# A change to a kernel

A Trainium2 kernel in raw Bass. Each change is traced through the code before it is run; then its result is given, and at the end why.

## The inputs

From the reference program:

~~~python
kernel_name = 'mk_gps_d2_gnn_r16_1bb50b'
~~~

The reference program's inputs, by name, type and shape:

~~~text
x: float32 [3125, 256]
src: int32 [100000]
dst: int32 [100000]
L0_gnn_W: float32 [256, 256]
L0_gnn_att_src: float32 [4, 64]
L0_gnn_att_dst: float32 [4, 64]
L0_gnn_bias: float32 [256]
L0_mix_ln1_g: float32 [256]
L0_mix_ln1_b: float32 [256]
L0_mix_Wx: float32 [256, 256]
L0_mix_bx: float32 [256]
L0_mix_Wq: float32 [32, 4]
L0_mix_Wk: float32 [32, 4]
L0_mix_Wv: float32 [32, 32]
L0_mix_Wo: float32 [256, 256]
L0_mix_bo: float32 [256]
L0_mix_ln2_g: float32 [256]
L0_mix_ln2_b: float32 [256]
L0_mix_W1: float32 [256, 1024]
L0_mix_b1: float32 [1024]
L0_mix_W2: float32 [1024, 256]
L0_mix_b2: float32 [256]
L0_ffn_Wr: float32 [256, 8]
L0_ffn_br: float32 [8]
L0_ffn_ln_g: float32 [8, 256]
L0_ffn_ln_b: float32 [8, 256]
L0_ffn_W1: float32 [8, 256, 1024]
L0_ffn_b1: float32 [8, 1024]
L0_ffn_W2: float32 [8, 1024, 256]
L0_ffn_b2: float32 [8, 256]
L1_gnn_W1: float32 [256, 512]
L1_gnn_a_src1: float32 [4, 128]
L1_gnn_a_dst1: float32 [4, 128]
L1_gnn_b1: float32 [512]
L1_gnn_W2: float32 [512, 512]
L1_gnn_a_src2: float32 [4, 128]
L1_gnn_a_dst2: float32 [4, 128]
L1_gnn_b2: float32 [512]
L1_gnn_W3: float32 [512, 256]
L1_gnn_a_src3: float32 [1, 256]
L1_gnn_a_dst3: float32 [1, 256]
L1_gnn_b3: float32 [256]
L1_gnn_M1: float32 [256, 256]
L1_gnn_mb1: float32 [256]
L1_gnn_M2: float32 [256, 128]
L1_gnn_mb2: float32 [128]
L1_gnn_M3: float32 [128, 256]
L1_gnn_mb3: float32 [256]
L1_mix_w_qkv: float32 [1536, 256]
L1_mix_w_out: float32 [256, 512]
L1_mix_b_out: float32 [256]
L1_ffn_sW1: float32 [256, 256]
L1_ffn_sb1: float32 [256]
L1_ffn_sW2: float32 [256, 128]
L1_ffn_sb2: float32 [128]
L1_ffn_sW3: float32 [128, 256]
L1_ffn_sb3: float32 [256]
L1_ffn_eW1: float32 [4, 256, 128]
L1_ffn_eb1: float32 [4, 128]
L1_ffn_eW2: float32 [4, 128, 64]
L1_ffn_eb2: float32 [4, 64]
L1_ffn_eW3: float32 [4, 64, 256]
L1_ffn_eb3: float32 [4, 256]
L1_ffn_gW: float32 [256, 4]
L1_ffn_gb: float32 [4]
~~~

## The kernel

This version passes the check below. Parts that the changes do not touch are left out, as marked.

~~~python
from contextlib import ExitStack
import concourse.bass as bass
from concourse import mybir
ALU = mybir.AluOpType
ACT = mybir.ActivationFunctionType
AX_X = mybir.AxisListType.X
F32 = mybir.dt.float32
BF16 = mybir.dt.bfloat16
I32 = mybir.dt.int32
ds = bass.ds
N = 3125
R = 125
T = N // R
# ... lines 14 to 71 left out
def stage_edge_codes(nc, m, X, x_rows, x_in, sums):
    HB = EP // 8
    with Stage(nc, "codes") as s:
# ... lines 75 to 88 left out
        hot, counted, summed, prefix = s.sem("hot"), s.sem("counted"), s.sem("summed"), s.sem("prefix")
# ... lines 90 to 92 left out
        def _(sp):
# ... lines 94 to 102 left out
            sp.wait_ge(summed, 3)
# ... lines 104 to 119 left out
        def _(dve):
# ... lines 121 to 123 left out
            nc.vector.tensor_copy(numbers[:], m.iota[0:R, 0:25].unsqueeze(2).to_broadcast([R, 25, 2]))
# ... lines 125 to 134 left out
            counting = numbers[:].unsqueeze(1).to_broadcast([R, HB // 2, 25, 2])
            with dve.Fori(0, 4) as i:
                for par in range(2):
                    dve.wait_ge(spent, i * 2 + par + 1)
                    for oh, x in ((ohu, wub), (ohv, wvb)):
                        code = x[:, ds((i * 2 + par) * HB, HB)].rearrange("p (x y) -> p x y", y=2).unsqueeze(2).to_broadcast([R, HB // 2, 25, 2])
# ... lines 141 to 146 left out
            nc.vector.tensor_reduce(hist[:], psh[0:25, :, 0:25].rearrange("p n b -> p b n"), AX_X, ALU.add).then_inc(summed, 1)
            dve.wait_ge(prefix, 1)
            nc.vector.tensor_reduce(base[:], psh[0:25, 0, 0:25], AX_X, ALU.add)
            nc.vector.tensor_copy(histT[:], psh[0:25, 1, 0:25]).then_inc(summed, 1)
            dve.wait_ge(prefix, 2)
            nc.vector.drain()
            nc.vector.tensor_scalar(lo[:], psh[0:25, 2, 0:25], base[:, 0:1], None, ALU.add).then_inc(summed, 1)
# ... lines 154 to 157 left out
        def _(pe):
# ... lines 159 to 167 left out
            pe.wait_ge(summed, 1)
            nc.tensor.matmul(psh[0:25, 0, 0:25], m.below[0:25, 0:25], hist[:], start=True, stop=True)
            nc.tensor.transpose(psh[0:25, 1, 0:25], hist[:], m.ident[0:25, 0:25]).then_inc(prefix, 1)
            pe.wait_ge(summed, 2)
# ... lines 172 to 175 left out
class Prepared:
    def __init__(self, W1, ROWS, H, F, J):
        flat, self.H, self.F, self.J = W1.rearrange("p a n -> p (a n)"), H, F, J
        HF, SC, W = H * F, 2 * H, 2 * J + D
# ... lines 180 to 183 left out
        self.both, self.wv = [take(flat, 2 * n).rearrange("p (x n) -> p x n", x=2) for n in (2 * J + HF + SC, D)]
        self.bm, self.bt = take(flat, W)[0:R], take(flat, HF)[0:R]
        self.wg = self.both[:, :, 2 * J:]
        at[0] = 0
        self.wx, self.wb, self.plain, self.att, self.prod = [take(ROWS, 2 * n).rearrange("p (x n) -> p x n", x=2) for n in (D, W, W, HF, HF)]
        self.spread = take(ROWS, 4 * R).rearrange("p (x n) -> p x n", x=4)
    def fold(self, nc):
        HF, SC = self.H * self.F, 2 * self.H
# ... lines 192 to 197 left out
def stage_keys(nc, m, a, K, steps, X, sums, pre):
    G, QK, HF = NW // R, 2 * pre.J, pre.H * pre.F
    W = QK + D
    with Stage(nc, "keys") as s:
# ... lines 202 to 213 left out
        loaded, ready, turned, summed, total, copied = [s.sem(x) for x in ("loaded", "ready", "turned", "summed", "total", "copied")]
        block = s.block()
        @block.sync
        def _(sp):
# ... lines 218 to 222 left out
            for x, v in enumerate((a["L0_gnn_att_src"], a["L0_gnn_att_dst"])):
# ... lines 224 to 234 left out
        def _(dve):
# ... lines 236 to 245 left out
            nc.vector.tensor_copy(steps, m.iota[:, 0:R].unsqueeze(2).to_broadcast([P, R, 2]))
            dve.wait_ge(mix_in, 64)
            nc.vector.tensor_copy(pre.spread[:, 0:2, :], gb[:, 2:4].unsqueeze(2).to_broadcast([P, 2, R]))
            nc.vector.tensor_copy(pre.spread[:, 2:4, :], bx[:].unsqueeze(2).to_broadcast([P, 2, R])).then_inc(spread_ready, 1)
# ... lines 250 to 252 left out
            for x in range(2):
                nc.vector.tensor_scalar(pre.both[:, x, 0:QK], psj[:, x, 0:QK], gb[:, x:x + 1], None, ALU.mult)
                nc.vector.tensor_scalar(pre.wv[:, x, :], psj[:, x, QK:W], gb[:, x:x + 1], None, ALU.mult)
            sums.finish(dve)
            dve.wait_ge(bias_full, 1)
            nc.vector.tensor_copy(pre.bm, pss[0:R, 0, 0:W])
# ... lines 259 to 273 left out
            nc.vector.tensor_reduce(cnt[:], inside[:].rearrange(flat), AX_X, ALU.add).then_inc(summed, 1)
# ... lines 275 to 277 left out
        def _(pe):
            pe.wait_ge(mix_in, 64)
            for x in range(2):
                for k in range(2):
                    last = nc.tensor.matmul(psj[:, x, 0:W], pre.wx[:, k, x * P:(x + 1) * P], pre.wb[:, k, :], start=(k == 0), stop=(k == 1))
            last.then_inc(joined, 1)
            pe.wait_ge(spread_ready, 1)
            for k in range(2):
                nc.tensor.matmul(pss[0:R, 0, 0:W], pre.spread[:, 2 + k, :], pre.wb[:, k, :], start=(k == 0), stop=False)
            pe.wait_ge(copied_plain, 1)
            for x in range(2):
                last = nc.tensor.matmul(pss[0:R, 0, 0:W], pre.spread[:, x, :], pre.plain[:, x, :], start=False, stop=(x == 1))
            last.then_inc(bias_full, 1)
            pe.wait_ge(ready, 1)
            for g in range(G):
                for j, x in enumerate((rel, b)):
# ... lines 294 to 296 left out
            pe.wait_ge(summed, 1)
            nc.tensor.matmul(pss[0:1, 0, 0:1], cnt[:], m.ones[0:R, 0:1], start=True, stop=True).then_inc(total, 1)
        @block.scalar
        def _(act):
            act.wait_ge(joined, 1)
            for x in range(2):
                last = nc.scalar.activation(pre.plain[:, x, :], psj[:, x, 0:W], ACT.Copy)
# ... lines 304 to 320 left out
def stage_counts_mix(nc, m, a, K, steps, ct, ct_out, pre, X, XN, mean, rstd, again, AL, HX, W1, W2):
    H, F, J = pre.H, pre.F, pre.J
    HF, SC, QK, HEADS, KR, MH, HALF = H * F, 2 * H, 2 * J, 8, 4, 8, PAIRS - 6
    SCORES, LAST = QK + HF, 2 * T - 1
    with Stage(nc, "merge") as s:
# ... lines 326 to 335 left out
        ps, pst, psh, psy = s.ps("ps", BANKS), s.ps("pst", 1), s.ps("psh", 2), s.ps("psy", 2)
        hot, full, free = s.sem("hot"), s.sem("full"), s.sem("free")
        fold_done, normed, turned, copied, projected = [s.sem(n) for n in ("fold_done", "normed", "turned", "copied", "projected")]
        gat_out, small_out, stepped, multiplied, exped = [s.sem(n) for n in ("gat_out", "small_out", "stepped", "multiplied", "exped")]
# ... lines 340 to 347 left out
        def _(sp):
            for n in range(TWOS):
                t0, t1 = 2 * n, min(2 * n + 2, T)
                sp.wait_ge(free, 7 * t1)
                tile_dma(sp, m.CTQ[:, :, t0 * R:t1 * R], ct[:, n % 2, :, 0:(t1 - t0) * R], ct_out[n % 2])
        @block.gpsimd
        def _(pool):
            nc.gpsimd.memset(qT[:], 1.0).then_inc(ones_set, 1)
            pool.dma_start(wo[:], a["L0_mix_Wo"].rearrange("(c p) n -> p c n", p=P)).then_inc(wo_in, 16)
            pool.dma_start(right[J:J + 1, :], a["L0_mix_bo"].unsqueeze(0)).then_inc(right_in, 16)
# ... lines 358 to 361 left out
            nc.gpsimd.memset(HX[:, :, :, F:F + 1], 1.0)
            pool.wait_ge(multiplied, 4)
# ... lines 364 to 366 left out
        def _(dve):
            def one_hot(n, part):
                t, ((p0, p1), jobs), c, (oh, c0) = n // 2, HALVES_[n % 2], part // 2, ((ohq, 0), (ohb, 2))[part % 2]
                numbers = steps.unsqueeze(1).to_broadcast([P, p1 - p0, R, 2])
                if n > 1 and part == 0:
                    dve.wait_ge(full, (n - 2) // 2 * 7 + (3 if n % 2 == 0 else 7))
                code = K[:, c0 + c, t, 2 * p0:2 * p1].rearrange("p (x y) -> p x y", y=2).unsqueeze(2).to_broadcast([P, p1 - p0, R, 2])
# ... lines 374 to 376 left out
            def projection(t):
                dve.wait_ge(projected, t + 1)
                nc.vector.tensor_tensor(HX[:, t, :, 0:F], psy[0:R, t % 2, QK:SCORES].rearrange("p (h f) -> p h f", h=H),
                                        pre.bt.rearrange("p (h f) -> p h f", h=H), ALU.add).then_inc(gat_out, 1)
            def softmaxes():
                dve.wait_ge(small_out, T)
                nc.vector.tensor_tensor(mix[:], mix[:], pre.bm[:, 0:QK].unsqueeze(1).to_broadcast([R, T, QK]), ALU.add)
# ... lines 384 to 387 left out
                nc.vector.tensor_tensor(q4, q4, red[:].unsqueeze(3).to_broadcast([R, T, HEADS, KR]), ALU.subtract)
                dve.wait_ge(multiplied, 1)
# ... lines 390 to 392 left out
                dve.wait_ge(multiplied, 2)
                nc.vector.tensor_tensor(k, k, pst[0:R, 0, R:R + J].unsqueeze(1).to_broadcast([R, T, J]), ALU.subtract)
# ... lines 395 to 398 left out
                nc.vector.tensor_tensor(k, k, again.unsqueeze(2).to_broadcast([R, T, J]), ALU.mult).then_inc(stepped, 1)
            def values():
                nc.vector.tensor_reduce(red[:], q4, AX_X, ALU.add)
                nc.vector.drain()
                nc.vector.reciprocal(red[:], red[:])
                nc.vector.drain()
                nc.vector.tensor_tensor(q4, q4, red[:].unsqueeze(3).to_broadcast([R, T, HEADS, KR]), ALU.mult)
                dve.wait_ge(multiplied, 3)
                nc.vector.reciprocal(inv[:], psy[0:J, 1, 0:1])
                nc.vector.drain()
                nc.vector.tensor_scalar(kx[:], psy[0:J, 0, 0:D], inv[:, 0:1], None, ALU.mult).then_inc(stepped, 1)
                dve.wait_ge(multiplied, 4)
# ... lines 411 to 413 left out
                dve.wait_ge(multiplied, 6)
# ... lines 415 to 424 left out
            def beat(e):
                if e + 3 < T:
                    hidden_norm(e + 3)
                if e % U == 0 and e < T:
# ... lines 429 to 431 left out
                    nc.vector.tensor_tensor(X[:, g, :], X[:, g, :], b2[:].unsqueeze(1).to_broadcast([R, U, D]), ALU.add)
# ... lines 433 to 463 left out
        def _(pe):
            def count(t, j, windows):
# ... lines 466 to 472 left out
                for x, w in enumerate(windows):
# ... lines 474 to 496 left out
            def softmaxes():
                pe.wait_ge(stepped, 1)
                nc.tensor.transpose(pst[0:J, 0, 0:R], kmax[:], m.ident[0:R, 0:R]).then_inc(multiplied, 1)
                pe.wait_ge(stepped, 2)
                nc.tensor.matmul(pst[0:R, 0, R:R + J], m.ones[0:J, 0:R], diag[:], start=True, stop=True).then_inc(multiplied, 1)
            def key_sums(tiles):
# ... lines 503 to 508 left out
                if tiles[-1] == T - 1:
                    last.then_inc(multiplied, 1)
            def values():
# ... lines 512 to 518 left out
                last.then_inc(multiplied, 1)
# ... lines 520 to 522 left out
                last.then_inc(multiplied, 1)
# ... lines 524 to 527 left out
                last.then_inc(multiplied, 1)
            def turn_queries(g):
                if g > 1:
                    pe.wait_ge(q_moved, g + 1)
                for j, t in enumerate(FOURS[g]):
                    last = nc.tensor.transpose(psh[0:J, g % 2, j * R:(j + 1) * R], q[:, t, :], m.ident[0:R, 0:R])
                last.then_inc(q_turned, 1)
            def mixed(g):
# ... lines 536 to 542 left out
                for j, t in enumerate(FOURS[g]):
# ... lines 544 to 573 left out
            for n in range(2 * T):
                t, jobs = n // 2, HALVES_[n % 2][1]
                for i, (j, windows) in enumerate(jobs):
# ... lines 577 to 600 left out
        def _(act):
# ... lines 602 to 648 left out
            for n in range(2 * T):
                t, jobs = n // 2, HALVES_[n % 2][1]
                for i, (j, windows) in enumerate(jobs):
# ... lines 652 to 666 left out
                if n == SUMMED:
                    act.wait_ge(q_turned, 1)
                    nc.scalar.activation(kxT[:].rearrange("p c j -> p (c j)"), pst[:, 0, 0:2 * J], ACT.Copy).then_inc(q_moved, 1)
                    act.wait_ge(multiplied, 5)
# ... lines 671 to 682 left out
def await_counts(eng, ct_out):
    for n, x in enumerate(ct_out):
        eng.wait_ge(x, 32 * len(range(n, TWOS, 2)))
def stage_counts_general(nc, m, wstart_rows, ct_out):
    BLOCKS = (EDGES + CAP - 1) // CAP
    with Stage(nc, "general") as s:
# ... lines 689 to 696 left out
        ps = s.ps("ps", 7)
# ... lines 698 to 701 left out
        def dve_part(dve):
            nc.vector.memset(tiny[:], TINY)
            dve.wait_ge(starts_in, 16)
            floor_div(nc, offw[:], m.pcol[0:R, 0:1].to_broadcast([R, R]), T * QW)
# ... lines 706 to 717 left out
            with dve.Fori(0, T) as t:
                dve.wait_ge(out, t * 32 + 32)
                nc.vector.memset(nl[:], 0.0).then_inc(zeroed, 1)
                with dve.Fori(0, BLOCKS) as r:
                    dve.wait_ge(loaded, t * (16 * BLOCKS) + r * 16 + 16)
                    nc.vector.tensor_tensor(relq[:], e[:, :, 0].unsqueeze(1).to_broadcast([P, T, 2]),
                                            wstart[:, ds(t * T, T)].unsqueeze(2).to_broadcast([P, T, 2]), ALU.subtract)
                    nc.vector.drain()
                    nc.vector.tensor_tensor(ohb[:], e[:, :, 1].unsqueeze(2).to_broadcast([P, 2, R]), iota.unsqueeze(1).to_broadcast([P, 2, R]), ALU.is_equal)
                    for c in range(2):
                        last = nc.vector.tensor_tensor(ohq[:, :, c], relq[:, :, c].unsqueeze(2).to_broadcast([P, T, QW]),
                                                       iota.unsqueeze(1).to_broadcast([P, T, QW]), ALU.is_equal)
# ... lines 730 to 747 left out
        def pe_part(pe):
            with pe.Fori(0, T) as t:
                with pe.Fori(0, BLOCKS) as r:
                    pe.wait_ge(hot, t * BLOCKS + r + 1)
                    for j, windows in JOBS:
                        for x, w in enumerate(windows):
# ... lines 754 to 782 left out
class Stats:
# ... lines 784 to 790 left out
    def finish(self, dve):
# ... lines 792 to 804 left out
        nc.vector.reciprocal(self.rstd, self.std[:])
        if self.again is not None:
# ... lines 807 to 811 left out
            nc.vector.reciprocal(self.again, self.std[:])
# ... lines 813 to 835 left out
        ps = s.ps("ps", U)
# ... lines 837 to 893 left out
        ps = s.ps("ps", 2 * MC)
# ... lines 895 to 922 left out
class RowProducts:
# ... lines 924 to 928 left out
        self.ps = s.ps("ps", 3 * len(outs))
        self.staged, self.full = s.sem("staged"), s.sem("full")
        self.free = [s.sem(f"free{n}") for n in range(readers)]
    def bank(self, k, o):
        return RING3[k] * len(self.outs) + o
    def psum(self, k, o):
        return self.ps[0:R, self.bank(k, o), 0:self.outs[o][0]]
# ... lines 936 to 947 left out
    def multiply(self, pe):
# ... lines 949 to 952 left out
        with pe.Fori(0, T // U) as i:
            for k in range(U):
# ... lines 955 to 958 left out
                for o, (width, rhs) in enumerate(self.outs):
                    for c, right in enumerate(rhs):
# ... lines 961 to 969 left out
def stage_gat_project(nc, m, g, feed, KC, w, att_s, att_d, bias, AL, HX, kept=None, ahead=None, folds=None):
    H, G, F = g.heads, HX.shape[2], HX.shape[3] - 1
    HF = G * F
    PARTS = max(HF // 256, 1)
    HP, WP = G // PARTS, HF // PARTS
    SC = 2 * H // PARTS
    from_rows = feed.shape[0] == N
    with Stage(nc, g.name + "p") as s:
# ... lines 978 to 984 left out
        ps = s.ps("ps", 3 * PARTS)
        loaded, folded, bias_in = s.sem("loaded"), s.sem("folded"), s.sem("bias_in")
        parts = KC if folds is not None else KC + 2
# ... lines 988 to 998 left out
        def _(sp):
            if folds is None:
                weights(sp)
                for j, x in enumerate((att_s, att_d)):
# ... lines 1003 to 1016 left out
        def _(pool):
            nc.gpsimd.memset(HX[:, :, :, F:F + 1], 1.0)
# ... lines 1019 to 1025 left out
        def _(pe):
# ... lines 1027 to 1045 left out
            if not from_rows:
                pe.wait_ge(loaded, 16 * parts)
# ... lines 1048 to 1051 left out
            else:
                turn(0, 0)
                pe.wait_ge(loaded, 16 * parts)
# ... lines 1055 to 1064 left out
        def _(dve):
            if folds is not None:
                nc.vector.tensor_copy(wt[:, :, :, WP:WP + SC], folds.rearrange("p c (x n) -> p c x n", x=PARTS)).then_inc(folded, 1)
            else:
                dve.wait_ge(loaded, 16 * parts)
# ... lines 1070 to 1080 left out
            with dve.Fori(0, T // U) as i:
                for k in range(U):
                    t = i * U + k
                    wait_apart(dve, s.tick, full, t + 1 + U)
                    nc.vector.tensor_tensor(HX[:, ds(t, 1), :, 0:F].rearrange("p o (x h) f -> p (o x) h f", x=PARTS),
# ... lines 1086 to 1100 left out
GROUPS = [(0, 9, 3, 3), (9, 8, 2, 4), (17, 8, 2, 4)]
NG = len(GROUPS)
TURN = 6
def stage_gat_attend(nc, m, g, AL, HX, OUT, X=None, spare=None):
    H, F, HG = g.heads, g.feat, min(g.heads, 2)
    PASSES, UT, BODY = H // HG, HG * T, HG * TURN
    LOOPED = 4 if HG == 2 else 3
    W = HG * F
    with Stage(nc, g.name + "a") as s:
# ... lines 1110 to 1114 left out
        raw, rec = s.sb("raw", [R, 2, HG, F + 1]), s.sb("rec", [R, 2, HG])
        y = s.sb("y", [R, 2, W])
        if g.out == "elu":
            low = s.sb("low", [R, 2, W])
# ... lines 1119 to 1129 left out
        def spread_bank(h, c):
            banks, per = GROUPS[c][2:]
            side = (h * NG + c) % 2
            return pst[0:R, 3 * side:3 * side + banks, 0:per * R]
# ... lines 1134 to 1188 left out
        def _(dve):
# ... lines 1190 to 1209 left out
            def invert(q, i, k):
                p = (q + k // HG) % 2
                dve.wait_ge(copied, (tile_of(q, i, k) + 1) * HG + 2)
                nc.vector.reciprocal(rec[:, p, :], raw[:, p, :, F]).then_inc(inverted, 1)
# ... lines 1214 to 1235 left out
        def _(act):
# ... lines 1237 to 1245 left out
            def weights(q, i, k, c):
                gi = unit(q, i, k) * NG + c
                a0, n, banks, per = GROUPS[c]
# ... lines 1249 to 1251 left out
                nc.scalar.activation(wt[:, side, 0:n * R].rearrange("p (b n) -> p b n", b=banks),
                                     pst[0:R, 3 * side:3 * side + banks, 0:per * R], ACT.Copy).then_inc(weighted, 1)
            def rows(q, i, k):
# ... lines 1255 to 1258 left out
                nc.scalar.activation(raw[:, (q + k // HG) % 2, k % HG, :], pso[0:R, unit(q, 0, k) % 2, 0:F + 1], ACT.Copy).then_inc(copied, 1)
# ... lines 1260 to 1272 left out
            def step(q, i, k):
# ... lines 1274 to 1284 left out
                if g.out == "elu" and (k - 3) % HG == HG - 1 and not before_all(q, i, k - 3):
                    low_part(q, i, k - 3)
            units(act, step, True)
            if g.out == "elu":
# ... lines 1289 to 1293 left out
        def _(pool):
            nc.gpsimd.tensor_scalar(cd[:], AL[:, H:2 * H, :], 0.8, None, ALU.mult).then_inc(offset_ready, 1)
            def rows(q, i, p, gp):
                t = i * 2 + p
                yt = y[:, gp, :] if g.out != "plain" else cols(OUT[:, ds(t, 1), :])
                pool.wait_ge(inverted, q * T + t + 1)
                if g.out == "elu" and not (q == 0 and isinstance(i, int) and i == 0):
                    wait_apart(pool, s.tick, y_out[gp], (i + (q * T + p) // 2) * 32)
                nc.gpsimd.tensor_tensor(yt.rearrange("p (h f) -> p h f", h=HG), raw[:, gp, :, 0:F],
                                        rec[:, gp, :].unsqueeze(2).to_broadcast([R, HG, F]), ALU.mult).then_inc(rows_free, 1)
                nc.gpsimd.drain()
                if g.out == "elu":
                    nc.gpsimd.tensor_scalar(low[:, gp, :], yt, 0.0, -3e38, ALU.min, ALU.max).then_inc(low_ready, 1)
                    nc.gpsimd.tensor_scalar(yt, yt, 3e38, 0.0, ALU.min, ALU.max)
                    nc.gpsimd.drain()
                    nc.gpsimd.tensor_scalar(yt, yt, -1.0, 1.0, ALU.add, ALU.mult)
                    nc.gpsimd.drain()
                    pool.wait_ge(low_exp, q * T + t + 1)
                    nc.gpsimd.tensor_tensor(yt, yt, low[:, gp, :], ALU.add)
                    nc.gpsimd.drain()
                if g.out == "relu":
                    nc.gpsimd.tensor_scalar(yt, yt, 3e38, 0.0, ALU.min, ALU.max)
                    nc.gpsimd.drain()
                    xt = cols(X[:, ds(t, 1), q * W:(q + 1) * W])
                    nc.gpsimd.tensor_tensor(xt, xt, yt, ALU.add)
                    nc.gpsimd.drain()
                elif g.out == "elu":
                    tile_dma(pool, OUT[ds(t * R, R), q * W:(q + 1) * W], yt, y_out[gp])
# ... lines 1322 to 1329 left out
            if g.out == "elu":
# ... lines 1331 to 1333 left out
        def _(pe):
# ... lines 1335 to 1337 left out
            def turn(q, i, k, c):
                gi = unit(q, i, k) * NG + c
                a0, n, banks, per = GROUPS[c]
# ... lines 1341 to 1343 left out
                for j in range(n):
                    col = (j % per) * R
                    last = nc.tensor.transpose(pst[0:R, 3 * side + j // per, col:col + R], x[:, ring(q, k), (a0 + j) * R:(a0 + j + 1) * R],
                                               m.ident[0:R, 0:R])
                last.then_inc(turned, 1)
            def gather(q, i, k, c):
# ... lines 1350 to 1355 left out
                for j in range(n):
                    a = a0 + j
                    last = nc.tensor.matmul(pso[0:R, unit(q, 0, k) % 2, 0:F + 1], wt[:, side, j * R:(j + 1) * R], HX[:, a, q * HG + k % HG, :],
# ... lines 1359 to 1367 left out
            for h in range(H):
                for c, (a0, n, banks, per) in enumerate(GROUPS):
# ... lines 1370 to 1372 left out
                    bank = spread_bank(h, c)
                    for j in range(n):
                        last = nc.tensor.transpose(bank[:, j // per, (j % per) * R:(j % per + 1) * R], AL[:, h, a0 + j:a0 + j + 1].to_broadcast([R, R]),
# ... lines 1376 to 1384 left out
def stage_gat_sums(nc, m, g, AL, HX, OUT, X=None, spare=None, ct_out=()):
    S, G, F = g.heads, HX.shape[2], HX.shape[3] - 1
    J = 1 if F == P else 2
    NS, NU, GR, XR, CR, YR = G // J * T, G * T, G // J, 2 * J + 1, 3 if spare is None else 4, 4 if g.out == "elu" else 2
    W, per, CH = J * (F + 1), 3, 8
    parts = [(0, R)] if J == 1 else [(0, 64), (64, R)]
    tiles = [range(per * c, per * c + per if c < CH - 1 else T) for c in range(CH)]
    most = 4
    with Stage(nc, g.name + "a") as s:
# ... lines 1394 to 1399 left out
        raw, rec = s.sb("raw", [R, J, T, F + 1]), s.sb("rec", [R, J, T])
        if g.out == "elu":
            y = s.sb("y", [R, YR, most, F])
            low = s.sb("low", [R, 2, most, F])
        ends, least, both = s.sb("ends", [R, 2 * S]), s.sb("least", [R, S]), s.sb("both", [R, 2 * S])
# ... lines 1405 to 1411 left out
        ps = s.ps("ps", 8)
# ... lines 1413 to 1417 left out
        risen, weighed, multiplied, summed, moved, divided = [s.sem(n) for n in ("risen", "weighed", "multiplied", "summed", "moved", "divided")]
# ... lines 1419 to 1427 left out
        def pieces(c):
            found = [(t, (t - tiles[c][0]) * W, k, 0, F + 1) for t in tiles[c] if t < per * CH for k in range(len(parts))]
            if c < 2 and J == 1:
                cut = 512 - per * W
                found.append((T - 1, per * W, 0) + ((0, cut), (cut, W))[c])
            elif c < 2:
                found.append((T - 1, per * W - c * (F + 1), c, 0, F + 1))
            return found
        def sections(n):
            return [(a0, a0 + k) for a0, k, _, _ in GROUPS] if n < 2 else [(0, T)]
        def upto(n, k=0):
            return sum(len(sections(i)) for i in range(n)) + k + 1
        def row_bank(h, c):
            banks, width = GROUPS[c][2:]
            side = (h * NG + c) % 2
            return ps[0:R, 3 * side:3 * side + banks, 0:width * R]
        def row_cols(h, c):
            a0, n, banks, _ = GROUPS[c]
            return grow[:, h, a0 * R:(a0 + n) * R].rearrange("p (b n) -> p b n", b=banks)
        @block.sync
        def _(sp):
            await_counts(sp, ct_out)
            for m_ in range(NS):
                if m_ == CR and S > 1:
                    sp.wait_ge(rows_ready, 1)
                    sp.dma_start(m.RW, turned[:]).then_inc(rows_kept, 16)
                    sp.wait_ge(rows_kept, 16)
                if m_ >= CR:
                    sp.wait_ge(weighed, upto((m_ - CR + 1) * J) - 1)
                h, j = (m_ // T + 1) * J + (m_ % T - CR) // 5, (m_ % T - CR) % 5
                if CR <= m_ % T < CR + 5 * J and h < S:
                    sp.dma_start(grow[25 * j:25 * (j + 1), h, :], m.RW[h * T:(h + 1) * T].rearrange("t r -> (t r)").partition_broadcast(25)).then_inc(rows_in[h], 16)
                sb = m_ % T
                tile_dma(sp, ct[:, m_ % CR, :], m.CT[sb * R:(sb + 1) * R], ct_in[m_ % CR])
        @block.gpsimd
        def _(pool):
            nc.gpsimd.memset(under[:], UNDER).then_inc(stepped, 1)
            if g.out == "elu":
                for n in range(G * CH):
                    gr, c = n // CH, n % CH
                    t0, t1 = tiles[c][0], tiles[c][-1] + 1
                    pool.wait_ge(y_ready, n + 1)
                    tile_dma(pool, OUT[t0 * R:t1 * R, gr * F:(gr + 1) * F].rearrange("(t p) f -> p t f", p=R), y[:, n % YR, 0:t1 - t0, :], y_out[n % YR])
                for k in range(YR):
                    pool.wait_ge(y_out[k], 32 * (G * CH // YR))
        @block.vector
        def _(dve):
            def prepare():
                nc.vector.tensor_reduce(ends[:, 0:S], AL[:, 0:S, :], AX_X, ALU.max)
                nc.vector.tensor_reduce(least[:], AL[:, 0:S, :], AX_X, ALU.min)
                nc.vector.drain()
                nc.vector.tensor_scalar(ends[:, S:2 * S], least[:], -1.0, None, ALU.mult).then_inc(stepped, 1)
                dve.wait_ge(crossed, 1)
                nc.vector.tensor_reduce(end[:], ps[0:2 * S, 0, 0:R], AX_X, ALU.max)
                nc.vector.drain()
                nc.vector.tensor_scalar(diag[:], m.ident[0:2 * S, 0:2 * S], end[:, 0:1], None, ALU.mult).then_inc(stepped, 1)
                dve.wait_ge(crossed, 2)
                nc.vector.tensor_copy(both[:], ps[0:R, 1, 0:2 * S])
                nc.vector.drain()
                nc.vector.tensor_tensor(middle[:], both[:, 0:S], both[:, S:2 * S], ALU.subtract)
                nc.vector.tensor_tensor(wide[:], both[0:1, 0:S], both[0:1, S:2 * S], ALU.add)
                nc.vector.drain()
                nc.vector.tensor_scalar(middle[:], middle[:], 0.5, None, ALU.mult)
                nc.vector.tensor_reduce(wide[:, 0:1], wide[:], AX_X, ALU.max)
                nc.vector.drain()
                nc.vector.tensor_tensor(far[:], AL[:, S:2 * S, :], middle[:].unsqueeze(2).to_broadcast([R, S, T]), ALU.add)
                nc.vector.tensor_tensor(near[:], AL[:, 0:S, :], middle[:].unsqueeze(2).to_broadcast([R, S, T]), ALU.subtract)
                nc.vector.tensor_scalar(wide[:, 0:1], wide[:, 0:1], SPAN, None, ALU.is_gt)
                nc.vector.drain()
                nc.vector.tensor_scalar(far[:], far[:], SPAN / 2, None, ALU.min).then_inc(stepped, 1)
                nc.vector.tensor_scalar(near[:], near[:], SPAN / 2, -SPAN / 2, ALU.min, ALU.max).then_inc(stepped, 1)
                nc.vector.tensor_tensor(m.flag[:], m.flag[:], wide[:, 0:1], ALU.max)
            def weigh(n):
                gr, sb, j = place(n)
                h, step = head(gr, j), n // J
                dve.wait_ge(ct_in[step % CR], 32 * (step // CR + 1))
                for k, (a, b) in enumerate(sections(n)):
                    dve.wait_ge(risen, upto(n, k))
                    part = x[:, n % XR, a * R:b * R]
                    nc.vector.scalar_tensor_tensor(out=part, in0=part, scalar=flat[:, h, sb:sb + 1], in1=ct[:, step % CR, a * R:b * R],
                                                   op0=ALU.add, op1=ALU.mult).then_inc(weighed, 1)
# ... lines 1509 to 1525 stand in the diff
                    nc.vector.tensor_scalar(low[:, n % 2, 0:t1 - t0, :], yt, 0.0, None, ALU.min).then_inc(low_ready, 1)
                else:
                    nc.vector.drain()
                    xt = X[:, t0:t1, cols]
                    nc.vector.scalar_tensor_tensor(out=xt, in0=yt, scalar=0.0, in1=xt, op0=ALU.max, op1=ALU.add).then_inc(divided, 1)
            def elu(gr, c):
                n, t0, t1 = gr * CH + c, tiles[c][0], tiles[c][-1] + 1
                yt = y[:, n % YR, 0:t1 - t0, :]
                dve.wait_ge(low_exp, n + 1)
                nc.vector.scalar_tensor_tensor(out=yt, in0=low[:, n % 2, 0:t1 - t0, :], scalar=-1.0, in1=yt, op0=ALU.add, op1=ALU.max).then_inc(y_ready, 1)
            prepare()
            if S > 1:
                dve.wait_ge(turned_ready, 1)
                nc.vector.tensor_copy(turned[:], ps[0:S * T, 6, 0:R]).then_inc(rows_ready, 1)
            for h in range(1, J):
                for c in range(NG):
                    dve.wait_ge(spread, h * NG + c + 1)
                    nc.vector.tensor_copy(row_cols(h, c), row_bank(h, c)).then_inc(row_dve, 1)
            dve.wait_ge(factors, 1)
            for n in range(NU + XR + CH + 2):
                if n < NU:
                    weigh(n)
                for gr in range(GR):
                    c = n - last(gr) - XR + J
                    if g.out == "elu" and 0 <= c - 2 < CH:
                        elu(gr, c - 2)
                    if 0 <= c < CH:
                        for j in range(J):
                            divide(gr, c, j)
        @block.scalar
        def _(act):
            def rise_part(n, a, b):
                gr, sb, j = place(n)
                h = head(gr, j)
                nc.scalar.activation(x[:, n % XR, a * R:b * R], grow[:, h, a * R:b * R], ACT.Relu, bias=minus[:, h, sb:sb + 1],
                                     scale=steep[:, h, sb:sb + 1]).then_inc(risen, 1)
            def rise(n):
                gr, sb, j = place(n)
                h = head(gr, j)
                if n >= XR:
                    act.wait_ge(multiplied, (n - XR) // J + 1)
                if h >= J and sb == 0:
                    act.wait_ge(rows_in[h], 80)
                elif j > 0 and n == j:
                    act.wait_ge(row_dve, j * NG)
                for a, b in sections(n):
                    rise_part(n, a, b)
            def move(gr, c):
                if gr > 0 and c == 0:
                    act.wait_ge(divided, gr * CH * J)
                if c < CH - 1:
                    act.wait_ge(summed, gr * (CH - 1) + c + 1)
                else:
                    act.wait_ge(multiplied, (gr + 1) * T)
                t0, n = tiles[c][0], per
                for j in range(J):
                    for k, (a, b) in enumerate(parts):
                        done = nc.scalar.activation(raw[a:b, j, t0:t0 + n, :], ps[64 * j:64 * j + b - a, c, 0:n * W].rearrange("p (t w) -> p t w", t=n)[:, :, k * (F + 1):(k + 1) * (F + 1)], ACT.Copy)
                    for t, col, k, f0, f1 in pieces(c)[n * len(parts):]:
                        a, b = parts[k]
                        done = nc.scalar.activation(raw[a:b, j, t, f0:f1], ps[64 * j:64 * j + b - a, c, col + k * (F + 1):col + k * (F + 1) + f1 - f0], ACT.Copy)
                done.then_inc(moved, 1)
            def lower(gr, c):
                n = gr * CH + c
                act.wait_ge(low_ready, n + 1)
                part = low[:, n % 2, 0:len(tiles[c]), :]
                nc.scalar.activation(part, part, ACT.Exp).then_inc(low_exp, 1)
            act.wait_ge(stepped, 4)
            nc.scalar.activation(far[:], far[:], ACT.Exp, bias=under[:], scale=0.8).then_inc(far_ready, 1)
            act.wait_ge(stepped, 5)
            nc.scalar.activation(flat[:], near[:], ACT.Exp, bias=under[:], scale=0.2)
            nc.scalar.activation(steep[:], near[:], ACT.Exp)
            nc.scalar.drain()
            nc.scalar.activation(minus[:], flat[:], ACT.Copy, scale=-1.0).then_inc(factors, 1)
            for c in range(NG):
                act.wait_ge(spread, c + 1)
                nc.scalar.activation(row_cols(0, c), row_bank(0, c), ACT.Copy).then_inc(row_act, 1)
                nc.scalar.drain()
                rise_part(0, *sections(0)[c])
            for n in range(1, NU + XR + CH):
                if n < NU:
                    rise(n)
# ... lines 1608 to 1614 stand in the diff
                    if g.out == "elu" and (0 if gr < GR - 1 else CH - 2) <= c < CH:
                        lower(gr, c)
        @block.tensor
        def _(pe):
            pe.wait_ge(stepped, 2)
            nc.tensor.transpose(ps[0:2 * S, 0, 0:R], ends[:], m.ident[0:R, 0:R]).then_inc(crossed, 1)
            pe.wait_ge(stepped, 3)
            nc.tensor.matmul(ps[0:R, 1, 0:2 * S], m.ones[0:2 * S, 0:R], diag[:], start=True, stop=True).then_inc(crossed, 1)
            pe.wait_ge(far_ready, 1)
            if S > 1:
                nc.tensor.transpose(ps[0:S * T, 6, 0:R], far[:].rearrange("p s t -> p (s t)"), m.ident[0:R, 0:R]).then_inc(turned_ready, 1)
            for h in range(J):
                for c, (a0, n, banks, width) in enumerate(GROUPS):
                    k = h * NG + c - 2
                    if k >= NG:
                        pe.wait_ge(row_dve, k - NG + 1)
                    elif k >= 0:
                        pe.wait_ge(row_act, k + 1)
                    bank = row_bank(h, c)
                    for j in range(n):
                        done = nc.tensor.transpose(bank[:, j // width, (j % width) * R:(j % width + 1) * R], far[:, h, a0 + j:a0 + j + 1].to_broadcast([R, R]),
                                                   m.ident[0:R, 0:R])
                    done.then_inc(spread, 1)
            pe.wait_ge(row_act, NG)
            if J > 1:
                pe.wait_ge(row_dve, (J - 1) * NG)
            if S > 1:
                pe.wait_ge(rows_ready, 1)
            def product(step, i, j, c, t, col, k, f0, f1):
                gr, sb = step // T, step % T
                a, b = parts[k]
                col += k * (F + 1)
                return nc.tensor.matmul(ps[64 * j:64 * j + b - a, c, col:col + f1 - f0], x[:, (step * J + j) % XR, t * R + a:t * R + b],
                                        HX[:, sb, gr * J + j, f0:f1], start=(sb == 0 and i == 0), stop=(sb == T - 1), skip_group_check=True)
            for step in range(2 // J):
                for q in range(NG):
                    a0, a1 = sections(0)[q]
                    pe.wait_ge(weighed, upto(step * J + J - 1, q))
                    for c in range(CH):
                        for i, piece in enumerate(pieces(c)):
                            if a0 * R < piece[0] * R + R <= a1 * R:
                                for j in range(J):
                                    done = product(step, i, j, c, *piece)
                done.then_inc(multiplied, 1)
            for step in range(2 // J, NS - 2):
                gr, sb = step // T, step % T
                pe.wait_ge(weighed, upto(step * J + J - 1))
                for c in range(CH):
                    if sb == 0 and gr > 0:
                        pe.wait_ge(moved, (gr - 1) * CH + c + 1)
                    for i, piece in enumerate(pieces(c)):
                        for j in range(J):
                            done = product(step, i, j, c, *piece)
                    if c == CH - 1:
                        done.then_inc(multiplied, 1)
                    elif sb == T - 1:
                        done.then_inc(summed, 1)
            for c in range(CH):
                for step in (NS - 2, NS - 1):
                    if c == 0:
                        pe.wait_ge(weighed, upto(step * J + J - 1))
                    for i, piece in enumerate(pieces(c)):
                        for j in range(J):
                            done = product(step, i, j, c, *piece)
                if c == CH - 1:
                    done.then_inc(multiplied, 2)
                else:
                    done.then_inc(summed, 1)
def stage_dense(nc, m, a, ROWS, X, back, mean, rstd):
    with Stage(nc, "dense") as s:
        s.sems.append(back)
        w1, w2, w3 = s.sb("w1", [P, 2, 2 * P]), s.sb("w2", [P, 2, P]), s.sb("w3", [P, D])
        b1, b2 = s.sb("b1", [P, 2]), s.sb("b2", [P, 1])
        xT, r1, r2 = s.sb("xT", [P, 2, 2, 4 * R]), s.sb("r1", [P, 2, 2, 4 * R]), s.sb("r2", [P, 2, 4 * R])
        pst, psh, psy = s.ps("pst", 2), s.ps("psh", 3), s.ps("psy", 3)
        loaded, turned, left_in, right_in = s.sem("loaded"), s.sem("turned"), s.sem("left_in"), s.sem("right_in")
        first, first_out, second, second_out, third, added = [s.sem(n) for n in ("first", "first_out", "second", "second_out", "third", "added")]
        sums = Stats(nc, s, mean, rstd)
        NGR = len(FOURS)
        block = s.block()
# ... lines 1695 to 1704 left out
        def _(pe):
            def turn(g):
# ... lines 1707 to 1709 left out
                for c in range(2):
                    for x, t in enumerate(FOURS[g]):
# ... lines 1712 to 1729 left out
            def layer3(g):
                pe.wait_ge(second_out, g + 1)
                for x, t in enumerate(FOURS[g]):
# ... lines 1733 to 1787 left out
def stage_add_row(nc, name, vectors, X, more=None):
    with Stage(nc, name) as s:
# ... lines 1790 to 1793 left out
        def _(sp):
            for j, v in enumerate(vectors):
                sp.dma_start(vt[:, j, :], v.partition_broadcast(R)).then_inc(loaded, 16)
        @block.vector
        def _(dve):
# ... lines 1799 to 1802 left out
            for j in range(len(vectors)):
                nc.vector.tensor_tensor(X, X, vt[:, j, :].unsqueeze(1).to_broadcast([R, T, D]), ALU.add)
                nc.vector.drain()
class SmallProduct:
    def __init__(self, nc, s, m, q, K, rows, X, banks=None):
# ... lines 1808 to 1812 left out
        self.moved, self.full, self.free = s.sem("q_moved"), s.sem("sum_full"), s.sem("sum_free")
# ... lines 1814 to 1818 left out
    def multiply(self, pe):
        nc, K = self.nc, self.K
        def turn(g):
            if g > 1:
                pe.wait_ge(self.moved, g - 1)
            for j, t in enumerate(FOURS[g]):
                last = nc.tensor.transpose(self.pst[0:K, g % 2, j * R:(j + 1) * R], self.q[:, t, :], self.m.ident[0:R, 0:R])
            last.then_inc(self.turned, 1)
        def multiply(g):
            pe.wait_ge(self.moved, g + 1)
            for j, t in enumerate(FOURS[g]):
# ... lines 1830 to 1839 left out
    def move(self, act):
        act.wait_ge(self.ones_set, 1)
        for g, tiles in enumerate(FOURS):
            act.wait_ge(self.turned, g + 1)
            if g > 2:
                act.wait_ge(self.full, FOURS[g - 3][-1] + 1)
            n = len(tiles) * R
            self.nc.scalar.activation(self.qT[0:self.K, g % 3, 0:n], self.pst[0:self.K, g % 2, 0:n], ACT.Copy).then_inc(self.moved, 1)
# ... lines 1848 to 1851 left out
def stage_norm_logits(nc, m, name, rows, mean, rstd, outT, w, b, E, PR, kept=None):
    RINGS = 4
    with Stage(nc, name) as s:
        wt, bt = s.sb("w", [P, 2, E]), s.sb("b", [R, E])
        xn = s.sb("xn", [R, RINGS, D]) if kept is None else None
        ps, psl = s.ps("ps", RINGS), s.ps("psl", 1)
# ... lines 1858 to 1866 left out
        def _(dve):
# ... lines 1868 to 1873 left out
            nc.vector.tensor_tensor(PR, psl[0:R, 0, 0:T * E].rearrange("p (t e) -> p t e", t=T), bt[:].unsqueeze(1).to_broadcast([R, T, E]), ALU.add)
# ... lines 1875 to 1901 left out
class GateMath:
# ... lines 1903 to 1906 left out
    def spread(self, x):
        return x.unsqueeze(2).to_broadcast([R, T, self.E])
# ... lines 1909 to 1911 left out
    def compute(self, dve):
        nc, PR, E, GATE, PICK = self.nc, self.PR, self.E, self.GATE, self.PICK
        wide = [R, T, E]
        drain = nc.vector.drain
        def divide(x):
# ... lines 1917 to 1919 left out
            nc.vector.reciprocal(self.red[:], self.red[:])
# ... lines 1921 to 1930 left out
        for e in range(E):
            pe_ = PR[:, :, e:e + 1].to_broadcast(wide)
# ... lines 1933 to 1936 left out
            if e < E - 1:
                after = [R, T, E - 1 - e]
                nc.vector.tensor_tensor(self.cmp[:, :, e + 1:], PR[:, :, e:e + 1].to_broadcast(after), PR[:, :, e + 1:], ALU.is_equal)
# ... lines 1940 to 1978 left out
def stage_route(nc, m, XN, AGAIN, GATE, PICK, TOKEN, PLACE, WGT, EID):
    E = 8
    with Stage(nc, "route") as s:
# ... lines 1982 to 1988 left out
        ps, psi = s.ps("ps", 2), s.ps("psi", 1)
# ... lines 1990 to 2015 left out
        def _(dve):
# ... lines 2017 to 2047 left out
            nc.vector.tensor_tensor(pos[:], pos[:], base[:].to_broadcast(wide), ALU.add)
# ... lines 2049 to 2056 left out
            for j, x in enumerate((low, high)):
                nc.vector.tensor_tensor(same[:], x[:], best[:, j:j + 1, :].to_broadcast(wide), ALU.is_equal)
# ... lines 2059 to 2069 left out
            for c in range(2):
                tile, value = intile[:, c, :, 0, :], m.place1[0:R].rearrange("p (c t) -> p c t", c=2)[:, c, :]
                tiles, lanes = [R, T, NT], [R, T, ET]
                nc.vector.tensor_tensor(tile, lane[:, c, :].unsqueeze(2).to_broadcast(tiles), m.iota[0:R, 0:NT].unsqueeze(1).to_broadcast(tiles), ALU.is_equal)
                nc.vector.tensor_tensor(inlane[:, c], best[:, c, :].unsqueeze(2).to_broadcast(lanes), m.iota[0:R, 0:ET].unsqueeze(1).to_broadcast(lanes), ALU.is_equal)
                drain()
                nc.vector.tensor_tensor(intile[:, c, :, 1, :], tile, gate[:, c, :].unsqueeze(2).to_broadcast(tiles), ALU.mult)
                drain()
                nc.vector.tensor_tensor(tile, tile, value.unsqueeze(2).to_broadcast(tiles), ALU.mult).then_inc(placed, 1)
# ... lines 2079 to 2100 left out
def stage_routed(nc, m, EID, TOKEN, PLACE, WGT, small, w1, WB, w_in, loads, GATE, b2, X, mean, rstd, layers):
# ... lines 2102 to 2104 left out
    with Stage(nc, "moe") as s:
# ... lines 2106 to 2116 left out
        for n, (w, att_s, att_d, fold_to) in enumerate(layers):
# ... lines 2118 to 2129 left out
        def _(sp):
# ... lines 2131 to 2141 left out
            for j in range(NT):
# ... lines 2143 to 2145 left out
                if j in FOLD_LOADS:
                    wt, att, arrived, w, att_s, att_d, _ = folding[FOLD_LOADS.index(j)]
                    sp.dma_start(wt, w.rearrange("(c p) n -> p c n", p=P)).then_inc(arrived, 16)
                    for x, v in enumerate((att_s, att_d)):
# ... lines 2150 to 2156 left out
            for k, g in enumerate(groups):
# ... lines 2158 to 2226 left out
        def _(dve):
# ... lines 2228 to 2256 left out
            for k, g in enumerate(groups):
# ... lines 2258 to 2267 left out
        def _(act):
# ... lines 2269 to 2275 left out
            sm_rows.move(act)
            sums.root(act)
def stage_linear_attention(nc, m, a, xT, WEFF, vectors, X):
# ... lines 2279 to 2281 left out
    with ExitStack() as cc:
        DOTS = cc.enter_context(nc.sbuf_tensor("lin_DOTS" + Names.tag, [P, PAIRS, P], F32))[:]
        with Stage(nc, "lina") as s:
# ... lines 2285 to 2287 left out
            both, eps = s.sb("both", [R, 2, HEADS]), s.sb("eps", [R, 1])
            ps, psd = s.ps("ps", 6), s.ps("psd", 1)
# ... lines 2290 to 2294 left out
            def _(sp):
                for c in range(2):
                    sp.dma_start(wkv[:, c], a["w_kvT"][c * P:(c + 1) * P]).then_inc(loaded, 16)
                for j, v in enumerate(vectors):
# ... lines 2299 to 2325 left out
            def _(dve):
# ... lines 2327 to 2333 left out
                nc.vector.tensor_tensor(blocks, blocks, wm[:].unsqueeze(2).to_broadcast([P, 4 * HEADS, DH]), ALU.subtract).then_inc(centred, 1)
# ... lines 2335 to 2337 left out
                def scale(t):
# ... lines 2339 to 2341 left out
                    nc.vector.reciprocal(both[:, t % 2, :], both[:, t % 2, :])
# ... lines 2343 to 2345 left out
                    nc.vector.tensor_tensor(kv[:, t % 3, 0].rearrange("p (h f) -> p h f", f=DH), ps[0:R, 2 * (t % 3), 0:IN].rearrange("p (h f) -> p h f", f=DH),
                                            both[:, t % 2, :].unsqueeze(2).to_broadcast([R, HEADS, DH]), ALU.mult).then_inc(k_ready, 1)
# ... lines 2348 to 2378 left out
        with Stage(nc, "linb") as s:
            wq, wo = s.sb("wq", [P, PAIRS, D]), s.sb("wo", [P, PAIRS, D])
            mo = s.sb("mo", [P, PAIRS, D])
            ps, psw = s.ps("ps", PAIRS), s.ps("psw", 2)
            loaded, full, moved, done = s.sem("loaded"), s.sem("full"), s.sem("moved"), s.sem("done")
# ... lines 2384 to 2389 left out
            def _(pe):
# ... lines 2391 to 2393 left out
                pe.wait_ge(moved, PAIRS)
# ... lines 2395 to 2397 left out
                last.then_inc(done, 1)
            @block.scalar
            def _(act):
                for x in range(PAIRS):
                    act.wait_ge(full, x + 1)
                    nc.scalar.activation(mo[:, x, :], ps[:, x, 0:D], ACT.Copy).then_inc(moved, 1)
                act.wait_ge(done, 1)
                nc.scalar.activation(WEFF, psw[:, :, 0:D], ACT.Copy)
def stage_rows_add(nc, m, name, parts, X, KEEP=None, kept=None):
    with Stage(nc, name) as s:
        loaded = s.sem("loaded")
        rhs, loads = [], []
        for j, (xT, c, w) in enumerate(parts):
# ... lines 2411 to 2415 left out
        rp = RowProducts(nc, s, [(xT, c) for xT, c, _ in parts], [(D, rhs)], 1, lambda pe: pe.wait_ge(loaded, 16 * len(loads)))
# ... lines 2417 to 2439 left out
def stage_last_ffn(nc, m, a, xT, PR, X, OUT, GB):
    E, PAIRS_ = 4, 2
    with Stage(nc, "ffn") as s:
# ... lines 2443 to 2474 left out
        def _(sp):
# ... lines 2476 to 2480 left out
            late = [(w2[:], a["L1_ffn_sW2"].rearrange("(c p) n -> p c n", p=P)), (b2[:], a["c_sb2"]), (c2[:], a["c_eb2"]),
                    (w3[:], a["L1_ffn_sW3"]), (e3[:], a["L1_ffn_eW3"].rearrange("(x o) p n -> (o p) x n", o=2)),
                    (b3[0:E, :], a["L1_ffn_eb3"]), (b3[E:E + 1, :], a["L1_ffn_sb3"].unsqueeze(0))]
# ... lines 2484 to 2488 left out
            for n, (moved, n0, n1) in enumerate(((2, 0, EARLY), (len(FOURS), EARLY, N))):
                sp.wait_ge(gate_moved, moved)
# ... lines 2491 to 2507 left out
        def _(pe):
            def layer(j, n):
# ... lines 2510 to 2514 left out
                for c, lhs in enumerate(left):
# ... lines 2516 to 2533 left out
            def turn(g):
                if g > 0:
                    pe.wait_ge(gate_moved, g)
                for x, t in enumerate(FOURS[g]):
# ... lines 2538 to 2609 left out
def build(nc, a, out):
# ... lines 2611 to 2625 left out
    with ExitStack() as ctx:
# ... lines 2627 to 2642 left out
        def networks(general):
# ... lines 2644 to 2652 left out
            with ExitStack() as cx:
# ... lines 2654 to 2693 left out
                g1, g2, g3 = Gat("g1", 4, P, "elu", 4), Gat("g2", 4, P, "elu", 4), Gat("g3", 1, D, "plain", 2)
# ... lines 2695 to 2773 left out
~~~

## The check

Each version is built for the chip and then run in the instruction-level simulator with its race detector on. The run must end, and the outputs must be finite and agree with the reference within bounds. A version can fail by a data race, a semaphore race, a deadlock, NaN or inf, wrong values, a read of memory that it has not written, or a refusal by the build. The simulator fills memory that was never written with NaN and refuses most reads of bytes that still belong to an earlier tile.

## Change 1, to the kernel above

~~~diff
--- before.py
+++ after.py
@@ -1509,17 +1509,34 @@
             def divide(gr, c, j):
                 n, t0, t1 = (gr * CH + c) * J + j, tiles[c][0], tiles[c][-1] + 1
                 cols = slice((gr * J + j) * F, (gr * J + j + 1) * F)
-                dve.wait_ge(moved, gr * CH + c + 1)
-                nc.vector.reciprocal(rec[:, j, t0:t1], raw[:, j, t0:t1, F])
-                nc.vector.drain()
-                over = rec[:, j, t0:t1].unsqueeze(2).to_broadcast([R, t1 - t0, F])
+                straight = g.out == "elu" and gr == GR - 1 and c > 1
+                if not straight:
+                    dve.wait_ge(moved, gr * CH + c + 1)
+                    nc.vector.reciprocal(rec[:, j, t0:t1], raw[:, j, t0:t1, F])
+                    nc.vector.drain()
+                    over = rec[:, j, t0:t1].unsqueeze(2).to_broadcast([R, t1 - t0, F])
+                else:
+                    if c < CH - 1:
+                        dve.wait_ge(summed, gr * (CH - 1) + c + 1)
+                    else:
+                        dve.wait_ge(multiplied, NS)
+                        dve.wait_ge(moved, gr * CH + 2)
+                        nc.vector.reciprocal(rec[:, j, T - 1:T], raw[:, j, T - 1:T, F])
+                    bank = ps[0:R, c, 0:per * W].rearrange("p (t w) -> p t w", t=per)
+                    nc.vector.reciprocal(rec[:, j, t0:t0 + per], bank[:, :, F])
+                    nc.vector.drain()
                 if g.out == "plain":
                     nc.vector.tensor_tensor(OUT[:, t0:t1, cols], raw[:, j, t0:t1, 0:F], over, ALU.mult).then_inc(divided, 1)
                     return
                 yt = y[:, n % YR, 0:t1 - t0, :] if g.out == "elu" else raw[:, j, t0:t1, 0:F]
                 if g.out == "elu" and n >= YR:
                     dve.wait_ge(y_out[n % YR], 32 * (n // YR))
-                done = nc.vector.tensor_tensor(yt, raw[:, j, t0:t1, 0:F], over, ALU.mult)
+                if straight:
+                    if c == CH - 1:
+                        nc.vector.tensor_scalar(yt[:, per, :], raw[:, j, T - 1, 0:F], rec[:, j, T - 1:T], None, ALU.mult)
+                    done = nc.vector.tensor_tensor(yt[:, 0:per, :], bank[:, :, 0:F], rec[:, j, t0:t0 + per].unsqueeze(2).to_broadcast([R, per, F]), ALU.mult)
+                else:
+                    done = nc.vector.tensor_tensor(yt, raw[:, j, t0:t1, 0:F], over, ALU.mult)
                 if g.out == "elu":
                     done.then_inc(divided, 1)
                     nc.vector.drain()
@@ -1608,7 +1625,8 @@
                 for gr in range(GR):
                     if n == last(gr) + XR - J:
                         for c in range(CH):
-                            move(gr, c)
+                            if not (g.out == "elu" and gr == GR - 1 and c > 1):
+                                move(gr, c)
                             if g.out == "elu" and gr == GR - 1 and c > 1:
                                 lower(gr, c - 2)
                     c = n - last(gr) - XR
~~~

### Trace

1. Hunks in order.
 - `divide`: new flag `straight` (elu, last group, c > 1). The old path (`moved` wait, reciprocal of `raw`, drain, `over`) stays under `not straight`.
 - The straight path waits on `summed`, or on `multiplied` and `moved`. It reads PSUM bank c of `ps` and writes `rec`.
 - The product: straight reads `bank` instead of `raw`, and for c = 7 one extra `tensor_scalar` writes `yt[:, per, :]`.
 - ACT loop: `move(gr, c)` is skipped for elu, gr = GR-1, c > 1. `lower(gr, c - 2)` stays.

2. Numbers. The elu layers are g1 and g2, built as `Gat(.., 4, P, "elu", 4)`, so F = 128, J = 1 and W = 129. G is `HX.shape[2]`, whose allocation is left out; 4 fits the four heads. Then GR = 4, NS = NU = 100, YR = 4, XR = 3. `tiles` gives c = 0..6 three tiles each and c = 7 tiles 21..24. `per * W` = 387 columns, within the 512 of one bank. `place`, `head` and `last` are left out; `last(3)` = 99 fits the loops.

3. Is tile 24 in bank 7? No. `pieces` takes t < 24 for every c and appends tile 24 for c < 2. Bank 0 holds columns 387..511 with f 0..124, and bank 1 holds columns 387..390 with f 125..128. The straight view `ps[0:R, c, 0:per * W]` for c = 7 covers tiles 21, 22 and 23 only. Tile 24 comes from `raw[:, j, T - 1, ...]`, written by the kept `move(3, 0)` and `move(3, 1)`. The denominator column 128 is in the second of these. The new wait `dve.wait_ge(moved, gr * CH + 2)` is 26, reached only after both moves, so numerator and denominator are both present.

4. Can `summed` pass before bank c is final? Groups 0..2 add 7 each at sb = 24, giving 21. In the final PE loop c is outermost with steps 98 and 99 inside, and each c < 7 ends with `done.then_inc(summed, 1)`. For c = 2 the DVE waits 24, which is met after bank 2's last matmul; for c = 6 it waits 28, the total. The increments are attached to matmuls, and the Trainium skill's TensorE page says matmuls complete in program order. Bank c is not written afterwards.

5. Is `multiplied` = NS reachable, and only at the end? Steps 0 and 1 add one each, steps 2..97 add 96, and bank 7 adds `done.then_inc(multiplied, 2)`. The values go 98, then 100. Since 100 follows the last product of bank 7, the wait neither passes early nor hangs.

6. Who needed the removed increments of `moved`? The total falls from 32 to 26. PE's `pe.wait_ge(moved, (gr - 1) * CH + c + 1)` reaches at most 2*8+7+1 = 24. Non-straight divides of group 3 (c = 0, 1) wait 25 and 26, and straight c = 7 waits 26. No printed wait in this stage asks for more. The skipped moves also took waits on `summed` and `multiplied` with them, but ACT then reads no PSUM for those banks, and `lower` has its own `low_ready` wait.

7. Does a bank conflict arise? DVE now reads banks 2..7. While it reads bank 2, PE may write bank 3 or later. When DVE reads bank c, PE has finished it. ACT last read bank 2 in group 2. PE waited on that `moved` value before overwriting, and DVE's read follows PE's work through `summed`. The pairs always sit in different banks or are ordered.

8. Deadlock over the tail. At n = 101, ACT runs move(0), move(1), then lower(0), which needs `low_ready` 25. DVE at n = 101 runs divide(3,0), waiting `moved` 25, which is already given. At n = 102 comes divide 1. At n = 103 comes elu(0), which waits `low_exp` 25 from lower(0), then divide 2. Middle trip: divide 5 (n = 106, item 29) waits `y_out[1]` at 32*7 = 224, which needs item 25, that is elu(1), issued at n = 104. Last: divide 7 at n = 108, elu(7) at n = 110, inside range 113. ACT's lower(6) and lower(7) fall at n = 108 and 109, inside its range that ends at 110. PE waits on none of this. The chain always leads to earlier work.

9. Same-engine hazards on DVE. Case c = 7: reciprocal of `rec[.., T-1:T]`, reciprocal of `rec[.., 21:24]`, then `nc.vector.drain()`, then both are used. The drain covers the scalar pointer use. The next two ops write disjoint rows `yt[:, 3, :]` and `yt[:, 0:3, :]`; the existing drain precedes the read of `yt` into `low`. `done` is always bound, and `divided` still rises once per divide.

10. Are slots reused safely? The `y_out` wait stands before both new writes to `yt`. `low[n % 2]` was read by elu(c-2) earlier on the same queue, with a drain between. ACT's `raw` writes in group 3 still wait `divided` = 24, and the straight code writes no `raw`.

11. Operands. `bank[:, :, F]` is [R, 3] against `rec[.., t0:t0+3]` [R, 3]. `bank[:, :, 0:F]` is [R, 3, 128] against `yt[:, 0:per]` and the broadcast. Only one tensor input is in PSUM, which the skill's PSUM page permits to VectorE, and outputs are fp32 in SBUF. The scalar `rec[:, j, T - 1:T]` is [R, 1]. `over` is undefined on the straight path, yet plain never sets `straight`, and the straight product does not read `over`.

12. Values. Columns are tile*129 + f, the same layout as `move`'s rearrange. Rows 0..124 match `ps[0:b - a]` at J = 1. Copying first or not gives the same fp32 numbers.

13. Weighing. No fault was found. The riskiest new access is the DVE read of bank c right behind PE, closed by `dve.wait_ge(summed, gr * (CH - 1) + c + 1)`. Next is tile 24, closed by the `moved` wait of 26. What remains is the unseen helpers and the stage end. The forecast is a pass.

Verdict before the run: it passes the check (chance of passing: 93 in 100).

### Result

The version passed the check.

## Why change 1 passed

A near version failed with a data race:

~~~text
PsumBankConflict: PSUM bank conflict (core 0): Activation READ(g1a_ps) and the earlier DVE READ(g1a_ps) both use PSUM bank 0, partitions 0-31, and nothing orders them: the earlier instruction is DVE instruction #1594 and engine Activation is only synchronized with DVE instructions through #1593.
Prior Instruction I-23876 : DVE Reciprocal wait:S[g1a_summed]>=22 out=[dt.float32@g1a_rec_set:[[25, 125], [1, 3]]] in=[dt.float32@g1a_ps_set+128:[[4096, 125], [129, 3]]] 
[cut]
~~~

From that version to this one:

~~~diff
--- before.py
+++ after.py
@@ -1510,5 +1510,5 @@
                 n, t0, t1 = (gr * CH + c) * J + j, tiles[c][0], tiles[c][-1] + 1
                 cols = slice((gr * J + j) * F, (gr * J + j + 1) * F)
-                straight = g.out == "elu" and gr == GR - 1
+                straight = g.out == "elu" and gr == GR - 1 and c > 1
                 if not straight:
                     dve.wait_ge(moved, gr * CH + c + 1)
@@ -1596,7 +1596,6 @@
                     act.wait_ge(multiplied, (gr + 1) * T)
                 t0, n = tiles[c][0], per
-                rest = g.out == "elu" and gr == GR - 1
                 for j in range(J):
-                    for k, (a, b) in enumerate(() if rest else parts):
+                    for k, (a, b) in enumerate(parts):
                         done = nc.scalar.activation(raw[a:b, j, t0:t0 + n, :], ps[64 * j:64 * j + b - a, c, 0:n * W].rearrange("p (t w) -> p t w", t=n)[:, :, k * (F + 1):(k + 1) * (F + 1)], ACT.Copy)
                     for t, col, k, f0, f1 in pieces(c)[n * len(parts):]:
~~~

The tightest place is banks 0 and 1 in the last group. They hold three whole tiles each and also the pieces of tile 24 (`cut = 512 - per * W`, 125 columns in bank 0 and 4 in bank 1), which ACT must copy to `raw` in `move`. Both DVE and ACT therefore want these banks once PE has finished.

The near version had `straight` without `c > 1`. DVE's reciprocal then read bank 0 on `summed` >= 22 (3*7 + 0 + 1), while ACT's `move(3, 0)` read the same bank on the same semaphore. The message names this pair: DVE instruction #1594, waiting `g1a_summed` >= 22, against an Activation read of bank 0, with nothing ordering them. Two reads suffice; the PSUM page says reads against reads collide too.

With `c > 1`, banks 0 and 1 go through `dve.wait_ge(moved, gr * CH + c + 1)`, 25 and 26, so DVE reads only `raw`. For banks 2 to 7 the guard `if not (g.out == "elu" and gr == GR - 1 and c > 1)` removes ACT's read, leaving DVE the only reader after `summed` 24 to 28 or `multiplied` 100. ACT's group 2 reads of those banks precede PE's rewrite through PE's `moved` wait. The two conditions match, so no bank has two unordered readers.

The trace in hindsight. The forecast was right. Step 7 decided it, with step 3 showing why tile 24 still goes through `raw`. Step 7 says "The pairs always sit in different banks or are ordered", which holds. Its opening, "DVE now reads banks 2..7", already leaves banks 0 and 1 of the last group to ACT, the very place where the near version raced. Step 2 rested on left-out lines for `place`, `head`, `last` and the allocation of `HX`; step 13 leaves the stage end open. The pass settles both for the simulator, along with the tail order of step 8; nothing was run on a chip.

To carry over. When one engine starts reading PSUM directly in place of another's copy, list for each bank every engine that still reads it and check that the condition adding the new reader matches the one removing the old, or that the two readers are ordered, since two unordered reads of one bank × quadrant by two engines also conflict.
